# A change to a kernel

A Trainium2 kernel in raw Bass. Each change is traced through the code before it is run; then its result is given, and at the end why.

## The inputs

From the reference program:

~~~python
kernel_name = 'mk_gnn_preln_d1_gnn_r8_b2c915'
_drawn_inputs = setup_inputs
def setup_inputs(seed: int=0):
    np.random.seed(seed)
    _w = jnp.asarray
    def _rec_inputs():
        import jax
        import jax.numpy as jnp
        _gk = jax.random.key(seed)
        x = -0.000202 + 1 * jax.random.normal(jax.random.fold_in(_gk, 1), (6250, 128), jnp.float32)
        src = jax.random.randint(jax.random.fold_in(_gk, 2), (100000,), 0, 6250, jnp.int32)
        dst = jax.random.randint(jax.random.fold_in(_gk, 3), (100000,), 0, 6250, jnp.int32)
        _o = jnp.argsort(dst, stable=True)
        src = src[_o]
        dst = dst[_o]
        edge_attr_128 = 9.41057e-06 + 1 * jax.random.normal(jax.random.fold_in(_gk, 11), (100000, 128), jnp.float32)
        return (x, src, dst, edge_attr_128)
    x, src, dst, edge_attr_128 = _rec_inputs()
    def _L0_gnn_setup():
        import jax, jax.numpy as jnp
        import numpy as np
        ALPHA = 0.2
        N_NODES = 6250
        N_EDGES = 200000
        IN_F = 128
        OUT_F = 128
        key = jax.random.key(seed)
        k1, k2, k3, k4, k5 = jax.random.split(key, 5)
        x = jax.random.normal(k1, (N_NODES, IN_F), dtype=jnp.float32)
        edge = jax.random.randint(k2, (2, N_EDGES), 0, N_NODES, dtype=jnp.int64)
        edge_embed = jax.random.normal(k3, (N_EDGES, OUT_F), dtype=jnp.float32)
        a = jax.random.normal(k4, (OUT_F, IN_F + OUT_F), dtype=jnp.float32) * (1.414 * np.sqrt(2.0 / (OUT_F + IN_F + OUT_F)))
        a_2 = jax.random.normal(k5, (1, OUT_F), dtype=jnp.float32) * (1.414 * np.sqrt(2.0 / (1 + OUT_F)))
        return {'x': x, 'edge': edge, 'edge_embed': edge_embed, 'a': a, 'a_2': a_2}
    _L0_gnn_all = _L0_gnn_setup()
    _L0_gnn_in = {k: v for k, v in _L0_gnn_all.items() if k in ('a', 'a_2')}
    del _L0_gnn_all
    return {'x': x, 'src': src, 'dst': dst, 'edge_attr_128': edge_attr_128, 'L0_gnn_a': _L0_gnn_in['a'], 'L0_gnn_a_2': _L0_gnn_in['a_2']}
def setup_inputs(seed=0):
    import zlib
    import numpy as np
    out = dict(_drawn_inputs(seed))
    spreads = {}
    factors = {}
    for name, (base, spread) in spreads.items():
        noise = np.random.default_rng([zlib.crc32(name.encode()), seed]).standard_normal(out[name].shape)
        drawn = base * np.exp(spread * noise) if base else spread * noise
        out[name] = jnp.asarray(drawn.astype(out[name].dtype))
    for name, factor in factors.items():
        out[name] = (out[name] * factor).astype(out[name].dtype)
    return out
~~~

## The kernel

This version passes the check below. Parts that the changes do not touch are left out, as marked.

~~~python
from contextlib import ExitStack
import numpy as np
import concourse.bass as bass
from concourse import mybir
ALU = mybir.AluOpType
ACT = mybir.ActivationFunctionType
F32 = mybir.dt.float32
BF16 = mybir.dt.bfloat16
I16 = mybir.dt.int16
I32 = mybir.dt.int32
U32 = mybir.dt.uint32
AX_X = mybir.AxisListType.X
ENGINE = mybir.EngineType
P = 128
NODES, EDGES, FEAT = 6250, 100000, 128
EPS = 1e-5
SLOPE = 0.2
TINY = 1e-12
WINDOWS = -(-NODES // P)
BUCKETS = WINDOWS + 1
LAST_ROWS = NODES - (WINDOWS - 1) * P
COLS = EDGES // P
TAIL = EDGES - COLS * P
GT = 8
RG = 7
RT = GT * RG
ROUNDS = -(-(COLS + 1) // RT)
TILES = ROUNDS * RT
GROUPS = ROUNDS * RG
LAST_FULL = COLS - (GROUPS - 1) * GT
CHUNKS = [7, 14, 32, 28, 12, 5]
assert sum(CHUNKS) == GROUPS and RT >= BUCKETS - 1
FIRST_GROUP = [sum(CHUNKS[:c]) for c in range(len(CHUNKS))]
END_GROUP = [sum(CHUNKS[:c + 1]) for c in range(len(CHUNKS))]
NSTEPS = [n + RG for n in CHUNKS]
FIRST_STEP = [sum(NSTEPS[:c]) for c in range(len(CHUNKS))]
STEPS = sum(NSTEPS)
UNITS = STEPS // RG
MAXT = max(CHUNKS) * GT
FULL = len(CHUNKS) - 2
STEP_MASK = (1 << 18) - GT * P
assert STEPS * GT * P <= STEP_MASK and STEPS % RG == 0
SLOTS = 2 * RG
ROW = FEAT + 4
PROB, PLACE = FEAT, FEAT + 1
SPAN = 9
RING = 56
ROWS = 64
SHIFT = 14
EXACT = 1 << 23
NW = 3
FIN_UNITS = -(-WINDOWS // NW)
ADD_LAG = 2
BACKS = RG
PER_BANK = 3
X_PART = 12
LAST_TILES = COLS + 1 - (GROUPS - 1) * GT
NO_CHECK = "the table's entries are clamped on chip"
FETCH = 5
AHEAD = 3
LEAD = RG - 2
PLACE_BUFS = 4
BLOCKS = -(-TILES // P)
PLAN = [
    ("stats",), ("hots", 0), ("dots", 0, 12), ("count", 0), ("dots", 12, 17), ("base", 0), ("dots", 17, WINDOWS), ("nodes",),
    ("feed", 0, 1), ("feed", 1, 5, "hots", 1), ("base", 1), ("feed", 6, 1), ("feed", 7, 6, "self"), ("table", 0),
    ("feed", 13, 7, "hots", 2), ("base", 2), ("feed", 20, 1), ("pairs", 0, 0, 14, 21, 4), ("feed", 29, 4), ("table", 1),
    ("pairs", 1, 0, 21, 33, 4), ("feed", 45, 7, "hots", 3), ("base", 3), ("feed", 52, 1), ("table", 2), ("feed", 53, 12),
    ("pairs", 2, 0, 28, 65, 3), ("feed", 77, 3, "hots", 4), ("base", 4), ("feed", 80, 1), ("table", 3),
    ("pairs", 2, 28, 35, 81, 3), ("pairs", 2, 35, 39, 84, 2), ("feed", 86, 3), ("feed", 89, 3, "hots", 5), ("base", 5),
    ("feed", 92, 1), ("table", 4), ("pairs", 3, 0, 14, 93, 1), ("pairs", 3, 14, 21, 95, 2), ("table", 5),
    ("pairs", 3, 21, 28, 97, 1), ("pairs", 3, 28, 35, 98, 0),
    ("pairs", 4, 0, 19, 98, 0), ("pairs", 5, 0, 12, 98, 0),
]
def ring_slot(g):
    return (g + SHIFT) % RING
def chunk_of(g):
    return max(c for c in range(len(CHUNKS)) if FIRST_GROUP[c] <= g)
def reads_before(g):
    n = 1
    for what, *at in PLAN:
        if what == "feed" and at[2:3] == ["hots"]:
            n += sum(at[0] + j < g for j in range(at[1]))
    return n
def parts_to(c):
    return sum(next((at[1] for what, *at in PLAN if what == "feed" and at[2:] == ["hots", d]), 1) for d in range(c))
def run_feeds(engine, g0, n, feed_group):
    hi = g0 + n - 1
    assert not any(g0 < g <= hi for g in FIRST_GROUP)
    if g0 < RG:
        for g in range(g0, hi):
            feed_group(g, chunk_of(g0))
    elif n > 2:
        with engine.Fori(g0, hi) as g:
            feed_group(g, chunk_of(g0))
    elif n == 2:
        feed_group(g0, chunk_of(g0))
    feed_group(hi, chunk_of(hi + 1))
def share(total, part, parts):
    return range(total * part // parts, total * (part + 1) // parts)
def stretches(c, s0, s1, g0, per):
    whole = (s1 - s0) // RG
    cuts = {0, whole}
    for r in range(whole):
        a, b = s0 + RG * r, s0 + RG * (r + 1)
        ends = b + FETCH > NSTEPS[c] or (c == 0 and a == 0) or c >= FULL
        if ends or any(per and g0 + per * r < g <= g0 + per * (r + 1) for g in [*FIRST_GROUP, GROUPS]):
            cuts |= {r, r + 1}
    cuts = sorted(cuts)
    return list(zip(cuts, cuts[1:])), whole
def run_pairs(engine, c, s0, s1, g0, per, step):
    after = {(j + 1) * RG // per - 1: j for j in range(per)}
    runs, whole = stretches(c, s0, s1, g0, per)
    for lo, hi in runs:
        def body(r):
            for j in range(RG):
                at = FIRST_STEP[c] + s0 + j
                which = s0 + RG * r + j, at % RG, r + at // RG, j < RG - 1
                if j in after:
                    step(c, *which, g0 + per * r + after[j], chunk_of(g0 + per * lo + after[j] + 1))
                else:
                    step(c, *which, None, None)
        if hi - lo == 1:
            body(lo)
        else:
            with engine.Fori(lo, hi) as r:
                body(r)
    left = s1 - s0 - RG * whole
    if left:
        after = {(j + 1) * left // per - 1: j for j in range(per)} if whole == 0 else {}
        for j in range(left):
            at = FIRST_STEP[c] + s0 + RG * whole + j
            which = s0 + RG * whole + j, at % RG, at // RG, j < left - 1
            g = g0 + after[j] if j in after else None
            step(c, *which, g, None if g is None else chunk_of(g + 1))
def dve_hots(c):
    return 6 if c >= FULL else 4
def hot_buffer(k):
    return 2 if k == RG - 1 else k % 2
def gnn_kernel(nc, x, src, edge_attr, a, a_2, out):
    ctx = ExitStack()
    with ctx:
        def sb(name, shape, dt):
            return ctx.enter_context(nc.sbuf_tensor(name, shape, dt))
        def sem(name):
            return ctx.enter_context(nc.semaphore(name))
        ordered = nc.dram_tensor("ordered_rows", [STEPS * GT * P, ROW], F32, kind="Internal").ap()
        self_part = nc.dram_tensor("self_part", [P, WINDOWS * ROW], F32, kind="Internal").ap()
        places = nc.dram_tensor("places", [TILES, P], BF16, kind="Internal").ap()
        feed = sb("feed", [P, SLOTS * GT * ROW], F32)
        back = sb("back", [P, BACKS * GT * ROW], F32)
        acc = sb("acc", [P, (BUCKETS + SPAN - 1) * ROW], F32)
        table = sb("table", [65, STEPS * GT], I32)
        hots = sb("hots", [P, 3 * GT, P], F32)
        place_rows = sb("place_rows", [P, PLACE_BUFS, GT * P], BF16)
        place_hot = sb("place_hot", [P, GT * P], BF16)
        score_parts = sb("score_parts", [P, 3, BUCKETS], BF16)
        score_rest = sb("score_rest", [P, BUCKETS], F32)
        place16 = sb("place16", [P, TILES], I16)
        bucket = sb("bucket", [P, TILES], BF16)
        dest = sb("dest", [P, SLOTS * GT], I32)
        junk = sb("junk", [P, GT, P], BF16)
        chosen = sb("chosen", [P, GT, BUCKETS + 1], F32)
        empty = sb("empty", [P, 1, GT * ROW], F32)
        lanes = sb("lanes", [P, P], BF16)
        node_w = sb("node_w", [P, FEAT], F32)
        A2T = sb("A2T", [P, FEAT], F32)
        A1w = sb("A1w", [P, FEAT], F32)
        ident = sb("ident", [P, P], F32)
        ident_bf = sb("ident_bf", [P, P], BF16)
        below = sb("below", [P, P], BF16)
        ones_bf = sb("ones_bf", [P, P], BF16)
        zeros = sb("zeros", [1, PER_BANK * (FEAT + 1)], BF16)
        lane = sb("lane", [P, 1], F32)
        bucket_no = sb("bucket_no", [P, BUCKETS], F32)
        row_parts = sb("row_parts", [P, GT, BUCKETS], F32)
        bits = sb("bits", [P, 4, GT], I32)
        started = sb("started", [BUCKETS, MAXT + RT], BF16)
        slide = sb("slide", [P, 2 * ROWS], BF16)
        pick = sb("pick", [ROWS, ROWS], BF16)
        earlier = sb("earlier", [ROWS, ROWS], F32)
        every = sb("every", [ROWS, ROWS], F32)
        group_rows = sb("group_rows", [ROWS, BUCKETS], F32)
        more_rows = sb("more_rows", [ROWS, BUCKETS], F32)
        base = sb("base", [ROWS, BUCKETS], F32)
        base_parts = sb("base_parts", [ROWS, 2, 2, BUCKETS], BF16)
        first_tile = sb("first_tile", [BUCKETS, 1], F32)
# ... lines 188 to 202 left out
        psum_set = sb("psum_set", [65, MAXT + RT + GT], I16)
# ... lines 204 to 210 left out
        FIN_SLOTS = -(-2 * WINDOWS * FEAT // (GT * BUCKETS))
        LAST_OVER = max(g for g in range(GROUPS) if ring_slot(g) < FIN_SLOTS)
        a_sb = hots[:, 14:16, :].rearrange("p c f -> p (c f)")
        a2_row = hots[0:1, 16, :]
        ones_row = hots[0:1, 17, :]
        a2_wide = hots[:, 18, :]
        place_bf = hots[:, 0:RG, :].bitcast(BF16).rearrange("p c f -> p (c f)")[:, 0:TILES]
        placeT = hots[:, 20:24, :].bitcast(BF16).rearrange("p c f -> p (c f)")[:, 0:BLOCKS * P]
        stats = feed[:, (SLOTS * GT - 3) * ROW:(SLOTS * GT - 3) * ROW + 6 * WINDOWS]
        psum = ctx.enter_context(nc.psum_tensor("psum", [P, 8 * 512], F32))
        psum_sets = psum[:, 0:6 * 512].rearrange("p (s b f) -> p s b f", s=2, b=3)
        SCORES = 6
        SPARE, FIRST_TILE = 400, 504
        PIECE = 13 * GT
        CONSTS, EDGE_W, NUMBERS, LANES, ZERO = 7, 0, FEAT, 192, 192 + P
        assert FEAT + BUCKETS <= LANES
        assert SPARE >= GT * BUCKETS and SPARE + PIECE <= FIRST_TILE and SPARE + 2 * BUCKETS <= FIRST_TILE and MAXT // GT < ROWS
        def pair_pieces(c):
            npairs = NSTEPS[c] * GT
            return [(lo, min(npairs, lo + PIECE)) for lo in range(0, npairs, PIECE)]
        def pieces_to(c):
            return sum(len(pair_pieces(d)) for d in range(c))
        def bank(b, lo, n, rows=P):
            return psum[0:rows, b * 512 + lo:b * 512 + lo + n]
        names = """a_loaded src_loaded pool_set released landed fed vec hots_made totals_done totals_read rows_known sums_done tiles_done bases_done rank_ready rank_picked rank_summed row_bits dest_done
            place16_done first_done started_done pairs_done table_done place_made placeT_done placeT_copied place_stored
# ... lines 237 to 250 left out
        place_sem = [sem(f"place{k}") for k in range(RG)]
        filled = [sem(f"filled{c}") for c in range(len(CHUNKS))]
        scattered = [sem(f"scattered{k}") for k in range(RG)]
        back_sem = [sem(f"back{k}") for k in range(RG)]
        feed_g = feed[:, :].rearrange("p (g r) -> p g r", r=GT * ROW)
        back_g = back[:, :].rearrange("p (g r) -> p g r", r=GT * ROW)
        edge_cols = edge_attr[0:COLS * P, :].rearrange("(p t) f -> p t f", t=COLS)
# ... lines 258 to 260 left out
        fin_x = ring[:, 0:2 * WINDOWS * FEAT].bitcast(F32).rearrange("p (w f) -> p w f", f=FEAT)
        own_rows = feed[:, 0:WINDOWS * FEAT].rearrange("p (w f) -> p w f", f=FEAT)
        assert WINDOWS * FEAT <= RG * GT * ROW and ROUNDS % 2 == 0
        last_T = hots[:, 0:2 * NW, :].rearrange("p (s k) f -> p s k f", s=2)
        def x_windows(dst):
            whole = x[0:(WINDOWS - 1) * P, :].rearrange("(w p) f -> p w f", p=P)
            parts = [(dst[:, w:w + X_PART, 0:FEAT], whole[:, w:w + X_PART, :]) for w in range(0, WINDOWS - 1, X_PART)]
            return parts + [(dst[0:LAST_ROWS, WINDOWS - 1, 0:FEAT], x[(WINDOWS - 1) * P:NODES, :])]
        PRODUCT, ADD = 32, 64
        LAST_WIN, LAST_OUT = (BUCKETS - 1) * ROW, 5 * 512 + (PER_BANK - 1) * (FEAT + 1)
        def load_values(engine, S, what, n, most):
            _, vals = nc.values_load_multi_w_load_instructions(
                table[what:what + 1, bass.ds(S * GT, n)], engines=[engine],
                min_val=0, max_val=most, skip_runtime_bounds_check_because=NO_CHECK)
            return [nc.s_assert_within(v, 0, most, skip_runtime_bounds_check_because=NO_CHECK) for v in vals]
        LAST = len(CHUNKS) - 1
        FINAL_LOADS = (WINDOWS - 1) // X_PART + 1 + 1
        FULL_STEP = FIRST_STEP[FULL]
        def aparts(c, S):
            return (S - FIRST_STEP[c]) * (GT - dve_hots(c)) + sum(NSTEPS[d] * (GT - dve_hots(d)) for d in range(c))
        def scatters(k, c):
            return GT * -(-(END_GROUP[c] - k) // RG) - (GT - LAST_TILES if c == LAST and k == RG - 1 else 0)
        def row_tags(slot):
            return feed_g[:, bass.ds(slot, 1), :].rearrange("p g (u r) -> p (g u) r", r=ROW)
        FILL_AHEAD, HEAD_FILLS = 8, 2
        fill_chunk = [max(c for c in range(len(CHUNKS)) if FIRST_STEP[c] <= RG * u) for u in range(UNITS)]
        fill_at = {(0, 3): 2, (0, 5): 3, (0, 6): 4, (1, 1): 5, (1, 3): 6, (1, 5): 7, (2, 0): 8, (2, 2): 9, (2, 4): 10}
        assert fill_chunk[HEAD_FILLS] == 1 and list(fill_at.values()) == list(range(HEAD_FILLS, 3 + FILL_AHEAD))
# ... lines 289 to 292 left out
        def _(sp):
            def load(g, slot, k):
                sp.dma_start(row_tags(slot)[:, :, 0:FEAT], edge_cols[:, bass.ds(g * GT, GT), :])\
                  .then_inc(load_sem[k], 16)
            def load_places(g, k):
                rows = places[bass.ds(g * GT, GT), :].rearrange("(a t) p -> a (t p)", a=1)
                sp.dma_start(place_rows[:, bass.ds(g % PLACE_BUFS, 1), :].rearrange("p a n -> p (a n)"),
                             rows.to_broadcast([P, GT * P])).then_inc(place_sem[k], 16)
# ... lines 301 to 308 left out
            def fill(r, c):
                sp.dma_start(ordered_g[bass.ds(r * RG, RG), :, :].rearrange("g p r -> p g r"),
                             empty[:, :, :].to_broadcast([P, RG, GT * ROW])).then_inc(filled[c], 16)
# ... lines 312 to 316 left out
            def announce(r, k):
                sp.wait_ge(load_sem[k], 16 * (r + 1))
                sp.wait_ge(place_sem[k], 16 * (r + 1))
                sp.sem_inc(landed, 1)
            def next_places(r, k):
                sp.wait_ge(place_hot_done, r * RG + k + AHEAD - PLACE_BUFS + 1)
                load_places(r * RG + k + AHEAD, (k + AHEAD) % RG)
# ... lines 324 to 335 left out
            def pass_ahead(r, k):
                r, k = r + (k + LEAD) // RG, (k + LEAD) % RG
                announce(r, k)
                if not isinstance(r, int) or r * RG + k + AHEAD < GROUPS:
                    next_places(r, k)
            def later_round(r):
                for k in range(RG):
                    if not isinstance(r, int):
                        if k == 0:
                            fill(r + FILL_AHEAD, c)
                    elif (r, k) in fill_at:
                        fill(fill_at[r, k], fill_chunk[fill_at[r, k]])
                    elif k == 0 and 3 <= r < UNITS - FILL_AHEAD:
                        fill(r + FILL_AHEAD, fill_chunk[r + FILL_AHEAD])
                    sp.wait_ge(scattered[k], 16 * GT * r)
                    load((r + 1) * RG + k, ((r + 1) % 2) * RG + k, k)
                    pass_ahead(r, k)
            for r in range(1, 3):
                later_round(r)
            for c in [*range(1, len(CHUNKS)), None]:
                rounds = [r for r in range(3, ROUNDS - 2) if (fill_chunk + [None] * FILL_AHEAD)[r + FILL_AHEAD] == c]
                if len(rounds) < 3 or c is None:
                    for r in rounds:
                        later_round(r)
                else:
                    with sp.Fori(rounds[0], rounds[-1] + 1) as r:
                        later_round(r)
# ... lines 363 to 368 left out
            for k in range(RG):
                sp.wait_ge(scattered[k], 16 * GT * r)
                slot = ((r + 1) % 2) * RG + k
                if k < RG - 1:
                    load((r + 1) * RG + k, slot, k)
                else:
                    last = feed_g[:, slot, :].rearrange("p (u r) -> p u r", r=ROW)
                    sp.dma_start(last[:, 0:LAST_FULL, 0:FEAT],
# ... lines 377 to 383 left out
            def start_chunk(c):
                for k in range(RG):
                    sp.wait_ge(scattered[k], 16 * scatters(k, c))
                for S in range(FIRST_STEP[c], FIRST_STEP[c] + FETCH):
                    k = S % RG
                    sp.wait_ge(step_done, S - RG + 1)
                    sp.dma_start(back_g[:, k:k + 1, :], ordered_g[bass.ds(S, 1), :, :].rearrange("g p r -> p g r")).then_inc(back_sem[k], 16)
# ... lines 391 to 395 left out
            for i in range(WINDOWS // RG):
                sp.wait_ge(result_done, RG * (i + 1))
                n = RG if i < WINDOWS // RG - 1 else RG - 1
                sp.dma_start(out_w[:, RG * i:RG * i + n, :], fin_x[:, RG * i:RG * i + n, :]).then_inc(stored, 16)
            sp.dma_start(out[(WINDOWS - 1) * P:NODES, :], fin_x[0:LAST_ROWS, WINDOWS - 1, :]).then_inc(stored, 16)
            sp.wait_ge(stored, 16 * (WINDOWS // RG + 1))
        @block.gpsimd
        def _(pool):
# ... lines 404 to 406 left out
            pool.memset(empty[:, :, :], 0.0).then_inc(pool_set, 1)
            pool.iota(bucket_no[:, :], [[1, BUCKETS]], base=0, channel_multiplier=0,
                      allow_small_or_imprecise_dtypes=True).then_inc(pool_set, 1)
            pool.iota(lane[:, :], [[1, 1]], base=0, channel_multiplier=1,
                      allow_small_or_imprecise_dtypes=True).then_inc(pool_set, 1)
            pool.memset(below[:, :], 1.0).then_inc(pool_set, 1)
# ... lines 413 to 421 left out
            pool.wait_ge(pool_set, 16)
            pool.affine_select(out=below[:, :], in_=below[:, :], compare_op=ALU.is_gt, fill=0.0, base=0,
                               pattern=[[1, P]], channel_multiplier=-1).then_inc(pool_set, 1)
            pool.affine_select(out=slide[:, :], in_=slide[:, :], compare_op=ALU.not_equal, fill=1.0, base=-ROWS,
                               pattern=[[1, 2 * ROWS]], channel_multiplier=0).then_inc(pool_set, 1)
            for m in (ident, ident_bf):
                pool.affine_select(out=m[:, :], in_=m[:, :], compare_op=ALU.not_equal, fill=1.0, base=0,
                                   pattern=[[-1, P]], channel_multiplier=1).then_inc(pool_set, 1)
            pool.iota(pair_no[:, :], [[1, MAXT + RT]], base=0, channel_multiplier=0,
                      allow_small_or_imprecise_dtypes=True).then_inc(pool_set, 1)
            pool.iota(psum_set[:, 0:(MAXT + RT) // (2 * GT) * 2 * GT], [[0, (MAXT + RT) // (2 * GT)], [3 * 512, 2], [0, GT]],
                      base=0, channel_multiplier=0, allow_small_or_imprecise_dtypes=True).then_inc(pool_set, 1)
            pool.iota(psum_set[:, (MAXT + RT) // (2 * GT) * 2 * GT:], [[3 * 512, (GT + (MAXT + RT) % (2 * GT)) // GT], [0, GT]],
                      base=0, channel_multiplier=0, allow_small_or_imprecise_dtypes=True).then_inc(pool_set, 1)
            tags = feed[:, :].rearrange("p (n r) -> p n r", r=ROW)
            pool.memset(tags[:, :, FEAT:ROW], 0.0).then_inc(pool_set, 1)
            pool.iota(lanes[:, :], [[1, P]], base=0, channel_multiplier=0,
                      allow_small_or_imprecise_dtypes=True).then_inc(pool_set, 1)
            pool.memset(pick[:, :], 0.0).then_inc(extra_set, 1)
            pool.memset(earlier[:, :], 1.0).then_inc(extra_set, 1)
            pool.memset(every[:, :], 1.0).then_inc(extra_set, 1)
            pool.wait_ge(extra_set, 3)
            pool.affine_select(out=pick[:, :], in_=pick[:, :], compare_op=ALU.not_equal, fill=1.0, base=0,
                               pattern=[[-1, ROWS]], channel_multiplier=1).then_inc(extra_set, 1)
            pool.affine_select(out=earlier[:, :], in_=earlier[:, :], compare_op=ALU.is_gt, fill=0.0, base=0,
                               pattern=[[1, ROWS]], channel_multiplier=-1).then_inc(extra_set, 1)
            pool.wait_ge(extra_set, 5)
            pool.affine_select(out=pick[:, :], in_=pick[:, :], compare_op=ALU.not_equal, fill=1.0, base=1 - ROWS,
                               pattern=[[0, ROWS]], channel_multiplier=1).then_inc(extra_set, 1)
            def scatter_round(r, parity):
                for k in range(RG):
# ... lines 453 to 461 left out
                    pool.sem_inc(released, 1)
                    for u in range(LAST_TILES if isinstance(r, int) and r == ROUNDS - 1 and k == RG - 1 else GT):
                        n = slot * GT + u
                        if first and u < GT - 1:
# ... lines 466 to 468 left out
                        pool.indirect_dma_start(
                            out=ordered, out_offset=bass.IndirectOffsetOnAxis(ap=dest[:, n:n + 1], axis=0),
                            in_=feed[:, n * ROW:(n + 1) * ROW], in_offset=None,
                        ).then_inc(scattered[k], 16)
            r = 0
            while r < ROUNDS:
# ... lines 475 to 477 left out
                if r % 2 == 0 and run >= 4:
# ... lines 479 to 481 left out
                    r += run // 2 * 2
                else:
                    scatter_round(r, r % 2)
                    r += 1
# ... lines 486 to 491 left out
        def _(act):
# ... lines 493 to 516 left out
            def fill(r):
                act.dma_start(ordered_g[r * RG:(r + 1) * RG, :, :].rearrange("g p r -> p g r"),
                              empty[:, :, :].to_broadcast([P, RG, GT * ROW])).then_inc(filled[fill_chunk[r]], 16)
            for r in range(HEAD_FILLS):
                fill(r)
            def node_relu():
                act.wait_ge(var_done, 1)
                act.activation(rstd[:, :], moments[:, :, 1], ACT.Sqrt, bias=eps_col[:, :]).then_inc(std_done, 1)
                for w in range(WINDOWS):
                    act.activation(acc[:, w * ROW:w * ROW + FEAT], acc[:, w * ROW:w * ROW + FEAT], ACT.Relu,
                                   bias=moments[:, w, 0:1]).then_inc(relu_done, 1)
            def windows_of(n):
                return slice(NW * n, min(WINDOWS, NW * n + NW))
            def save(n):
                at = windows_of(n)
                act.wait_ge(self_done, n + 1)
                act.copy(acc_w[:, at, 0:FEAT], bank(2 + n % 2, 0, (at.stop - at.start) * P).rearrange("p (k f) -> p k f", f=P))\
                   .then_inc(self_copied, 1)
# ... lines 535 to 563 left out
            def feed_group(g, c):
                if not isinstance(g, int) or g > 0:
                    scale_rows(g - 1)
                if isinstance(g, int) and g == GROUPS - 1:
                    scale_rows(g)
                if isinstance(g, int) and (0, g) in fill_at:
                    fill(fill_at[0, g])
            def read_back(S, k):
                act.dma_start(back_g[:, k:k + 1, :],
                              ordered_g[bass.ds(S, 1), :, :].rearrange("g p r -> p g r")).then_inc(back_sem[k], 16)
            def start_chunk(c):
                if 0 < c < LAST - 1:
                    act.wait_ge(step_done, FIRST_STEP[c] - RG + FETCH)
                for q in range(RG):
                    act.wait_ge(scattered[q], 16 * scatters(q, c))
                if c < LAST - 1:
                    for S in range(FIRST_STEP[c], FIRST_STEP[c] + FETCH):
                        read_back(S, S % RG)
            def step(c, s, k, turn):
                S = FIRST_STEP[c] + s
                if not isinstance(S, int) or S >= 2:
                    act.wait_ge(step_done, S - 1)
                if not isinstance(s, int) or s + FETCH < NSTEPS[c]:
                    read_back(S + FETCH, (k + FETCH) % RG)
                act.wait_ge(back_sem[k], 16 * (turn + 1))
                if isinstance(S, int) and S == 0:
                    act.wait_ge(self_saved, 16)
                if not isinstance(S, int) or S > 0:
                    act.wait_ge(act_hot, S)
                tags = back_g[:, k, :].rearrange("p (u r) -> p u r", r=ROW)
                n, mine = dve_hots(c), GT - dve_hots(c)
                for u in range(n, GT):
                    v = u - n
                    act.activation(apart[:, v * P:(v + 1) * P], lanes[:, :], ACT.Abs, bias=tags[:, u, PLACE:PLACE + 1],
                                   scale=-1.0).then_inc(apart_done, 1)
                act.wait_ge(apart_done, aparts(c, S) + mine)
                u0 = hot_buffer(k) * GT
                act.activation(hots[:, u0 + n:u0 + GT, :].rearrange("p u n -> p (u n)"), apart[:, 0:mine * P], ACT.Relu,
                               bias=1.0, scale=-1.0).then_inc(act_hot, 1)
                if c >= FULL and FULL_STEP + ADD_LAG <= S:
                    act.wait_ge(acc_done, S - ADD_LAG + 1)
                    act.copy(psum_sets[:, S % 2, 1:, 0:PER_BANK * (FEAT + 1)],
                             empty[:, 0, 0:2 * PER_BANK * (FEAT + 1)].rearrange("p (b f) -> p b f", b=2)).then_inc(rest_cleared, 1)
            def paired(c, s, k, turn, more, g, of):
                step(c, s, k, turn)
                if g is not None:
                    feed_group(g, of)
            for what, *at in PLAN:
                if what == "stats":
                    node_relu()
                elif what == "feed" and len(at) > 2:
                    for j in range(at[1]):
                        feed_group(at[0] + j, None)
                        for n in share(FIN_UNITS, j, at[1]) if at[2] == "self" else ():
                            self_unit(n)
                elif what == "feed":
                    run_feeds(act, *at[:2], feed_group)
                elif what == "pairs":
                    if at[1] == 0:
                        start_chunk(at[0])
# ... lines 624 to 636 left out
        def _(pe):
# ... lines 638 to 652 left out
            def hots_of(g, u, n):
                return hots_ring[:, bass.ds(ring_slot(g), 1), u * BUCKETS:(u + n) * BUCKETS]
            def totals(c, part, parts, g=None):
                if g is not None:
                    pe.wait_ge(rank_picked, g + 1)
                todo = share(CHUNKS[c], part, parts)
                for n in todo:
                    pe.wait_ge(hots_made, FIRST_GROUP[c] + n + 1)
                    last = pe.matmul(bank(SCORES, 0, GT * BUCKETS, ROWS), slide[:, ROWS - n:2 * ROWS - n],
                                     hots_of(FIRST_GROUP[c] + n, 0, GT).rearrange("p a n -> p (a n)"),
                                     start=n == todo[0], stop=n == todo[-1])
                last.then_inc(totals_done, 1)
            def base_sums(c):
                pe.wait_ge(rows_known, parts_to(c + 1))
                if c == 0:
                    pe.wait_ge(extra_set, 6)
                n = CHUNKS[c]
                pe.matmul(bank(SCORES, SPARE, BUCKETS, n), earlier[0:n, 0:n], group_rows[0:n, :], start=True, stop=True)
                pe.matmul(bank(SCORES, SPARE + BUCKETS, BUCKETS, n), every[0:n, 0:n], group_rows[0:n, :], start=True, stop=True)                  .then_inc(sums_done, 1)
# ... lines 672 to 686 left out
            def table_sums(c):
                pe.wait_ge(bases_done, c + 1)
                pe.matmul(bank(SCORES, FIRST_TILE, 1, BUCKETS), tiles_before[0:1, c % 2, :], ident[0:1, 0:1], start=True, stop=True)\
                  .then_inc(first_done, 1)
                pe.wait_ge(started_done, c + 1)
                for n, (lo, hi) in enumerate(pair_pieces(c)):
                    if n > 0:
                        pe.wait_ge(piece_read, pieces_to(c) + n)
                    pe.matmul(bank(SCORES, SPARE, hi - lo, 65), ones_bf[0:BUCKETS, 0:65], started[:, lo:hi],
                              start=True, stop=True).then_inc(pairs_done, 1)
            def self_product(n):
                pe.wait_ge(selfT_copied, n + 1)
                if n >= 2:
                    pe.wait_ge(self_copied, n - 1)
                for k in range(min(WINDOWS, NW * n + NW) - NW * n):
                    last = pe.matmul(bank(2 + n % 2, k * P, P), last_T[:, n % 2, k, :], A1w[:, :], start=True, stop=True)
                last.then_inc(self_done, 1)
            def self_unit(n):
                if n == 0:
                    pe.wait_ge(relu_done, WINDOWS)
                if n >= 2:
                    pe.wait_ge(selfT_copied, n - 1)
                for k, w in enumerate(range(NW * n, min(WINDOWS, NW * n + NW))):
                    last = pe.transpose(bank(n % 2, k * P, P), acc_w[:, w, 0:FEAT], ident[:, :])
                last.then_inc(selfT_done, 1)
                if n > 0:
                    self_product(n - 1)
                if n == FIN_UNITS - 1:
                    self_product(n)
            def look_up(g):
                pe.wait_ge(place_hot_done, g + 1)
                pe.wait_ge(rank_picked, g + 1)
                if isinstance(g, int):
                    pe.wait_ge(totals_read, reads_before(g))
                for u in range(GT):
                    for part in range(3):
                        last = pe.matmul(bank(SCORES, u * BUCKETS, BUCKETS), place_hot[:, u * P:(u + 1) * P],
                                         score_parts[:, part, :], start=part == 0, stop=part == 2)
                last.then_inc(node_scores, 1)
            def feed_group(g, c, sort=None):
                if not isinstance(g, int) or g < GROUPS - 1:
                    block_ranks(g + 1, c)
                    if sort is not None:
                        totals(*sort, g + 1)
                    look_up(g + 1)
            ahead = []
            def step(c, s, k, turn, more, g, of):
                S = FIRST_STEP[c] + s
                if g is not None and (not isinstance(g, int) or g < GROUPS - 1):
                    block_ranks(g + 1, of)
                outs = ahead.pop() if ahead else load_values(ENGINE.PE, S, PRODUCT, GT, LAST_OUT)
                if not isinstance(S, int) or S >= 2:
                    pe.wait_ge(acc_done, S - 1)
                if isinstance(S, int) and S == 0:
                    pe.wait_ge(rest_zero, 1)
                pe.matmul(psum_sets[:, bass.ds(S % 2, 1), 0, 0:PER_BANK * (FEAT + 1)], zeros[:, 0:P], zeros[:, :],
                          start=True, stop=False, skip_group_check=True)
                for u in range(GT):
                    if u == 0:
                        pe.wait_ge(dve_hot, S + 1)
                        if c >= FULL and S >= FULL_STEP + ADD_LAG:
                            pe.wait_ge(rest_cleared, S - ADD_LAG - FULL_STEP + 1)
                    if u == dve_hots(c):
                        pe.wait_ge(act_hot, S + 1)
                    if u == GT // 2:
                        if more:
                            ahead.append(load_values(ENGINE.PE, S + 1, PRODUCT, GT, LAST_OUT))
                    n = (k * GT + u) * ROW
                    last = pe.matmul(psum[:, bass.ds(outs[u], FEAT + 1)], hots[:, hot_buffer(k) * GT + u, :],
                                     back[:, n:n + FEAT + 1], start=False, stop=u == GT - 1,
                                     skip_group_check=True)
                last.then_inc(step_done, 1)
                if g is not None and (not isinstance(g, int) or g < GROUPS - 1):
                    look_up(g + 1)
            for what, *at in PLAN:
                if what == "hots":
                    totals(at[0], 0, 1)
                elif what == "base":
                    base_sums(at[0])
                elif what == "table":
                    table_sums(at[0])
                elif what == "nodes":
                    block_ranks(0, 0)
                    pe.wait_ge(parts_done, 1)
                    look_up(0)
                elif what == "feed" and at[2:3] == ["hots"]:
                    for j in range(at[1]):
                        feed_group(at[0] + j, chunk_of(at[0] + j + 1), (at[3], j, at[1]))
                elif what == "feed" and at[2:3] == ["self"]:
                    for j in range(at[1]):
                        feed_group(at[0] + j, chunk_of(at[0] + j + 1))
                        for n in share(FIN_UNITS, j, at[1]):
                            self_unit(n)
                elif what == "feed":
                    run_feeds(pe, *at, feed_group)
                elif what == "pairs":
                    if at[1] == 0:
                        pe.wait_ge(table_done, at[0] + 1)
                    run_pairs(pe, *at, step)
            pe.wait_ge(acc_done, STEPS)
            def last_products(n):
                pe.wait_ge(scaledT_copied, n + 1)
                if n >= 2:
                    pe.wait_ge(result_done, NW * (n - 1))
                for k in range(min(WINDOWS, NW * n + NW) - NW * n):
                    last = pe.matmul(bank(2 + n % 2, k * P, P), last_T[:, n % 2, k, :], A2T[:, :], start=True, stop=True)
                last.then_inc(out_ready, 1)
# ... lines 794 to 803 left out
        def _(dve):
            made = [0]
            def done(ins):
                made[0] += 1
                ins.then_inc(vec, 1)
                dve.wait_ge(vec, made[0])
# ... lines 810 to 815 left out
            def make_hots(g, n):
                shape = [P, n * GT, BUCKETS]
                dve.tensor_tensor(hots_ring[:, ring_slot(g):ring_slot(g) + n, :].rearrange("p g (t w) -> p (g t) w", w=BUCKETS),
                                  bank(CONSTS, NUMBERS, BUCKETS).rearrange("p (a w) -> p a w", a=1).to_broadcast(shape),
                                  bucket[:, g * GT:(g + n) * GT].rearrange("p (t a) -> p t a", a=1).to_broadcast(shape),
                                  ALU.is_equal).then_inc(hots_made, n)
            def add_totals(c, part):
                n = parts_to(c) + part + 1
                dve.wait_ge(totals_done, n)
                rows = group_rows if part == 0 else more_rows
                dve.tensor_reduce(rows[:, :], bank(SCORES, 0, GT * BUCKETS, ROWS).rearrange("p (u b) -> p b u", u=GT),
                                  axis=AX_X, op=ALU.add).then_inc(totals_read, 1)
                dve.wait_ge(totals_read, n)
                if part == 0:
                    dve.sem_inc(rows_known, 1)
                else:
                    dve.tensor_tensor(group_rows[:, :], group_rows[:, :], more_rows[:, :], ALU.add).then_inc(rows_known, 1)
            def base_chunk(c):
                n = CHUNKS[c]
                dve.wait_ge(sums_done, c + 1)
                ti, tiles, to, before = (v[0:n, :] for v in (window_tiles_i, window_tiles, tiles_to, tiles_before[:, c % 2, :]))
# ... lines 837 to 841 left out
                dve.wait_ge(tiles_done, c + 1)
                done(dve.scalar_tensor_tensor(out=base[0:n, :], in0=before, scalar=float(P), in1=bank(SCORES, SPARE, BUCKETS, n),
                                              op0=ALU.mult, op1=ALU.add))
                whole, rest = base_parts[0:n, c % 2, 0, :], base_parts[0:n, c % 2, 1, :]
                dve.tensor_copy(whole, base[0:n, :]).then_inc(vec, 1)
                dve.memset(base_parts[:, c % 2, 1, :], float(FIRST_STEP[c] * GT * P)).then_inc(vec, 1)
                made[0] += 2
                dve.wait_ge(vec, made[0])
                dve.tensor_tensor(rest, base[0:n, :], whole, ALU.subtract).then_inc(bases_done, 1)
            def table_chunk(c):
                if c == 0:
# ... lines 853 to 866 left out
                passed = since.rearrange("q (s n) -> q s n", n=GT)
                adds = table[ADD:ADD + 1, s0 * GT:s0 * GT + npairs].rearrange("q (s n) -> q s n", n=GT)
                row, wide = float(ROW), FEAT + 1
                done(dve.tensor_tensor(passed, steps, steps[:, :, 0:1].to_broadcast([65, npairs // GT, GT]), ALU.subtract))
# ... lines 871 to 880 left out
                done(dve.scalar_tensor_tensor(out=wrap, in0=since, scalar=float(wide), in1=wrap, op0=ALU.mult, op1=ALU.add))
                dve.tensor_copy(table[PRODUCT:PRODUCT + 1, s0 * GT:s0 * GT + npairs], wrap[PRODUCT:PRODUCT + 1])\
                   .then_inc(table_done, 1)
                dve.wait_ge(table_done, c + 1)
# ... lines 885 to 903 left out
            def node_dots(lo, hi):
                dve.wait_ge(weights_copied, 4)
                for w in range(lo, hi):
                    dve.wait_ge(relu_done, w + 1)
                    dve.scalar_tensor_tensor(out=node_terms[:, w, :], in0=acc[:, w * ROW:w * ROW + FEAT], scalar=1.0,
                                             in1=node_w[:, :], op0=ALU.mult, op1=ALU.mult,
                                             accum_out=score[:, w:w + 1]).then_inc(dots_done, 1)
            def nodes():
                dve.wait_ge(std_done, 1)
                done(dve.reciprocal(rstd[:, :], rstd[:, :]))
                dve.wait_ge(dots_done, WINDOWS)
                full, rest = score[:, :], score_rest[:, 0:WINDOWS]
                done(dve.tensor_tensor(full, full, rstd[:, :], ALU.mult))
                done(dve.tensor_copy(score_parts[:, 0, 0:WINDOWS], full))
                done(dve.tensor_tensor(rest, full, score_parts[:, 0, 0:WINDOWS], ALU.subtract))
                done(dve.tensor_copy(score_parts[:, 1, 0:WINDOWS], rest))
                done(dve.tensor_tensor(rest, rest, score_parts[:, 1, 0:WINDOWS], ALU.subtract))
                dve.tensor_copy(score_parts[:, 2, 0:WINDOWS], rest).then_inc(parts_done, 1)
# ... lines 922 to 940 left out
            def start_places(g):
                dve.wait_ge(landed, g + 1)
                dve.tensor_scalar(place_hot[:, :], place_rows[:, bass.ds(g % PLACE_BUFS, 1), :].rearrange("p a n -> p (a n)"),
                                  lane[:, :], None, ALU.is_equal).then_inc(place_hot_done, 1)
            def pick_ranks(g):
                dve.wait_ge(rank_ready, g + 1)
                dve.tensor_tensor(row_parts[:, :, :], bank(SCORES, 0, GT * BUCKETS).rearrange("p (t w) -> p t w", w=BUCKETS),
                                  hots_ring[:, bass.ds(ring_slot(g), 1), :].rearrange("p a (t w) -> p (a t) w", w=BUCKETS),
                                  ALU.mult).then_inc(rank_picked, 1)
            def edge_dot(g, u):
                dve.scalar_tensor_tensor(out=junk[:, u, :],
                                         in0=feed[:, bass.ds(((g % SLOTS) * GT + u) * ROW, FEAT)],
                                         scalar=1.0, in1=bank(CONSTS, EDGE_W, FEAT), op0=ALU.mult, op1=ALU.mult,
                                         accum_out=chosen[:, u, BUCKETS:BUCKETS + 1]).then_inc(edge_dots, 1)
            def start_group(g, todo=(), c=None, part=None):
                start_places(g)
                for u in range(GT):
                    if u == GT // 2:
                        for h in todo:
                            make_hots(h, 1)
                        pick_ranks(g)
                    edge_dot(g, u)
                    rank_rows(g, u)
                    if todo and u == GT - 2:
                        add_totals(c, part)
# ... lines 966 to 983 left out
            def feed_group(g, c):
                end_group(g)
                if not isinstance(g, int) or g < GROUPS - 1:
                    start_group(g + 1)
            def feed_and_make(g0, n, c):
                for j in range(n):
                    todo = [FIRST_GROUP[c] + i for i in share(CHUNKS[c], j, n)]
                    end_group(g0 + j)
                    start_group(g0 + j + 1, todo, c, j)
            def add_step(S, first_win, others):
# ... lines 994 to 997 left out
                def wait():
                    dve.wait_ge(step_done, S + 1)
                    if not isinstance(S, int) or S > 0:
                        dve.wait_ge(acc_done, S)
                if others is None:
                    wait()
                    dve.tensor_tensor(sums, sums, new, ALU.add).then_inc(acc_done, 1)
                    return
                with dve.If(others >= PER_BANK * ROW):
                    wait()
# ... lines 1008 to 1013 left out
            def add_back(S):
                if isinstance(S, int) and S >= FULL_STEP:
                    add_step(S, load_values(ENGINE.DVE, S, ADD, 1, LAST_WIN)[0], None)
                else:
                    add_step(S, *load_values(ENGINE.DVE, S, ADD, 2, LAST_WIN))
            def step(c, s, k, turn, more, g, of):
                S = FIRST_STEP[c] + s
                lag = not isinstance(S, int) or S >= ADD_LAG
                if isinstance(S, int) and S == 0:
                    dve.wait_ge(self_saved, 16)
                    dve.memset(psum_sets[:, :, 1:, 0:PER_BANK * (FEAT + 1)], 0.0).then_inc(rest_zero, 1)
                    dve.memset(acc[:, :], 0.0).then_inc(acc_zero, 1)
                    dve.wait_ge(acc_zero, 1)
                if lag:
                    add_back(S - ADD_LAG)
                if g is not None:
                    end_group(g)
                dve.wait_ge(back_sem[k], 16 * (turn + 1))
                n = dve_hots(c)
                shape, u0 = [P, n, P], hot_buffer(k) * GT
                tags = back_g[:, k, :].rearrange("p (u r) -> p u r", r=ROW)
                dve.tensor_tensor(hots[:, u0:u0 + n, :],
                                  bank(CONSTS, LANES, P).rearrange("p (a n) -> p a n", a=1).to_broadcast(shape),
                                  tags[:, 0:n, PLACE:PLACE + 1].to_broadcast(shape),
                                  ALU.is_equal).then_inc(dve_hot, 1)
                if g is not None and (not isinstance(g, int) or g < GROUPS - 1):
                    start_group(g + 1)
            for what, *at in PLAN:
                if what == "hots":
                    dve.wait_ge(consts_done, 3)
                    make_hots(FIRST_GROUP[at[0]], CHUNKS[at[0]])
                elif what == "count":
                    add_totals(at[0], 0)
                elif what == "dots":
                    node_dots(*at)
                elif what == "base":
                    base_chunk(at[0])
                elif what == "table":
                    table_chunk(at[0])
                elif what == "stats":
                    node_stats()
                elif what == "nodes":
# ... lines 1056 to 1058 left out
                    for u in range(GT):
                        edge_dot(0, u)
                        rank_rows(0, u)
                elif what == "feed" and at[2:3] == ["hots"]:
                    feed_and_make(at[0], at[1], at[3])
                elif what == "feed":
                    run_feeds(dve, *at[:2], feed_group)
                elif what == "pairs":
# ... lines 1067 to 1079 left out
            def add_self(n):
                for w in range(NW * n, min(WINDOWS, NW * n + NW)):
                    dve.scalar_tensor_tensor(out=fin_x[:, w, :], in0=own_rows[:, w, :], scalar=kept[:, w:w + 1],
                                             in1=fin_x[:, w, :], op0=ALU.mult, op1=ALU.add).then_inc(self_added, 1)
            def result(n):
                dve.wait_ge(out_ready, n + 1)
                for k, w in enumerate(range(NW * n, min(WINDOWS, NW * n + NW))):
                    if n % 2:
                        dve.wait_ge(pool_added, n // 2 + 1)
                    else:
                        dve.wait_ge(self_added, w - NW * (n // 2) + 1)
                    dve.scalar_tensor_tensor(out=fin_x[:, w, :], in0=bank(2 + n % 2, k * P, P), scalar=inv[:, w:w + 1],
                                             in1=fin_x[:, w, :], op0=ALU.mult, op1=ALU.add).then_inc(result_done, 1)
# ... lines 1093 to 1098 left out
_INS = [("x", F32), ("src", I32), ("edge_attr_128", F32), ("L0_gnn_a", F32), ("L0_gnn_a_2", F32)]
def kernel(x, src, dst, edge_attr_128, L0_gnn_a, L0_gnn_a_2):
# ... lines 1101 to 1105 left out
    for name, dt in _INS:
        arr = np.ascontiguousarray(given[name])
        arrays[f"in_{name}"] = arr
        args.append(nc.dram_tensor(f"in_{name}", arr.shape, dt, kind="ExternalInput").ap())
    args.append(nc.dram_tensor("out_0", (NODES, FEAT), F32, kind="ExternalOutput").ap())
# ... lines 1111 to 1114 left out
~~~

## The check

Each version is built for the chip and then run in the instruction-level simulator with its race detector on. The run must end, and the outputs must be finite and agree with the reference within bounds. A version can fail by a data race, a semaphore race, a deadlock, NaN or inf, wrong values, a read of memory that it has not written, or a refusal by the build. The simulator fills memory that was never written with NaN and refuses most reads of bytes that still belong to an earlier tile.

## Change 1, to the kernel above

~~~diff
--- before.py
+++ after.py
@@ -28,7 +28,7 @@
 TILES = ROUNDS * RT
 GROUPS = ROUNDS * RG
 LAST_FULL = COLS - (GROUPS - 1) * GT
-CHUNKS = [7, 14, 32, 28, 12, 5]
+CHUNKS = [7, 14, 34, 26, 12, 5]
 assert sum(CHUNKS) == GROUPS and RT >= BUCKETS - 1
 FIRST_GROUP = [sum(CHUNKS[:c]) for c in range(len(CHUNKS))]
 END_GROUP = [sum(CHUNKS[:c + 1]) for c in range(len(CHUNKS))]
@@ -65,11 +65,10 @@
     ("stats",), ("hots", 0), ("dots", 0, 12), ("count", 0), ("dots", 12, 17), ("base", 0), ("dots", 17, WINDOWS), ("nodes",),
     ("feed", 0, 1), ("feed", 1, 5, "hots", 1), ("base", 1), ("feed", 6, 1), ("feed", 7, 6, "self"), ("table", 0),
     ("feed", 13, 7, "hots", 2), ("base", 2), ("feed", 20, 1), ("pairs", 0, 0, 14, 21, 4), ("feed", 29, 4), ("table", 1),
-    ("pairs", 1, 0, 21, 33, 4), ("feed", 45, 7, "hots", 3), ("base", 3), ("feed", 52, 1), ("table", 2), ("feed", 53, 12),
-    ("pairs", 2, 0, 28, 65, 3), ("feed", 77, 3, "hots", 4), ("base", 4), ("feed", 80, 1), ("table", 3),
-    ("pairs", 2, 28, 35, 81, 3), ("pairs", 2, 35, 39, 84, 2), ("feed", 86, 3), ("feed", 89, 3, "hots", 5), ("base", 5),
-    ("feed", 92, 1), ("table", 4), ("pairs", 3, 0, 14, 93, 1), ("pairs", 3, 14, 21, 95, 2), ("table", 5),
-    ("pairs", 3, 21, 28, 97, 1), ("pairs", 3, 28, 35, 98, 0),
+    ("pairs", 1, 0, 21, 33, 4), ("feed", 45, 2), ("feed", 47, 7, "hots", 3), ("base", 3), ("feed", 54, 1), ("table", 2), ("feed", 55, 11),
+    ("pairs", 2, 0, 28, 66, 3), ("feed", 78, 2, "hots", 4), ("base", 4), ("feed", 80, 1), ("table", 3),
+    ("pairs", 2, 28, 35, 81, 3), ("pairs", 2, 35, 41, 84, 2), ("feed", 86, 2), ("feed", 88, 3, "hots", 5), ("base", 5),
+    ("table", 4), ("feed", 91, 1), ("table", 5), ("pairs", 3, 0, 14, 92, 1), ("pairs", 3, 14, 28, 94, 2), ("pairs", 3, 28, 33, 98, 0),
     ("pairs", 4, 0, 19, 98, 0), ("pairs", 5, 0, 12, 98, 0),
 ]
 def ring_slot(g):
@@ -134,7 +133,7 @@
             g = g0 + after[j] if j in after else None
             step(c, *which, g, None if g is None else chunk_of(g + 1))
 def dve_hots(c):
-    return 6 if c >= FULL else 4
+    return 6 if c >= FULL - 1 else 4
 def hot_buffer(k):
     return 2 if k == RG - 1 else k % 2
 def gnn_kernel(nc, x, src, edge_attr, a, a_2, out):
~~~

### Trace

1. Diff, in order.
 - `CHUNKS` becomes [7,14,34,26,12,5]. This alters `FIRST_GROUP`, `END_GROUP`, `NSTEPS`, `FIRST_STEP` and `MAXT`, so `started`, `psum_set`, `hots_ring` use and `table` offsets.
 - `PLAN`: feeds, pairs, bases and tables of chunks 2 to 5 are regrouped. "base",5 is now followed directly by "table",4, then "feed",91,1, then "table",5.
 - `dve_hots`: chunk 3 now has 6 one-hots on DVE and 2 on ACT. This touches `hots`, `apart`, `apart_done`, `dve_hot` and `act_hot`.

2. Sizes. 7+14+34+26+12+5 = 98 = `GROUPS`. `FIRST_GROUP` = 0,7,21,55,81,93. `NSTEPS` = 14,21,41,33,19,12, which sum to 140 as before. `FIRST_STEP` = 0,14,35,76,109,128. `MAXT` is 272, and 34 < `ROWS`. `psum_set` is 336 wide: the first iota fills 20*16 = 320 and the second 2*8 = 16, so it is fully written. `started` grows by 32 bytes per partition. The SBUF total cannot be formed from the printed lines, and the visible growth is small.

3. Does the fill schedule still match the chunks? `fill_chunk` takes the largest c with `FIRST_STEP[c] <= 7u`: unit 10 starts at 70 (chunk 2), unit 11 at 77 (chunk 3), unit 16 at 112 (chunk 4), unit 19 at 133 (chunk 5). The list is the same as with 74 in place of 76. Step 76 lies in unit 10 and is counted in `filled[2]`; the wait in `scatter_round` is left out. SP issues the last chunk-3 fill, unit 15, at round 7, k = 0, and group 55 is in round 7 as well. Reaching it needs `place_hot_done` no higher than 53, which does not depend on scattering group 55. No cycle appears.

4. Plan coverage. Feeds 45-46, 47-53, 54, 55-65; pairs 2 from g0 = 66 with 4 rounds of 3 gives 66-77; then 78-79, 80, 81-83, 84-85, 86-87, 88-90, 91; pairs 3 gives 92-93 and 94-97. Every group occurs once. Pairs 2 runs 28+7+6 = 41 steps and pairs 3 runs 14+14+5 = 33. For the six left steps `after` is {2:0, 5:1}. With `per` = 0, the call for 28 to 33 has `whole` = 0 and `after` is empty, with no division by zero. The assertion in `run_feeds` holds for 45-46, 55-65 and 86-87.

5. Is each base known before its first group starts? Group 55 starts in feed 54, after base 3; group 81 in feed 80, after base 4; group 93 at the last step of the first round of pairs 3, after base 5. `stretches` cuts that round because 92 < 93 <= 93. These hold.

6. Ring reuse. Chunk 3 writes groups 55-80 during feeds 47-53, over groups up to 24. Chunk 4 writes 81-92 during feeds 78-79, over 25-36. All those were finished long before. `LAST_OVER` stays 73, and groups 74-97 use slots 32-55, above `fin_x`. Totals parts: `parts_to` takes 7, 2 and 3 from the plan, and `reads_before` counts the same entries, so `totals_read` and `rows_known` agree.

7. Hot split. For chunk 3 `aparts` uses 2 per step, and 4 per step for the chunks before. ACT increments `apart_done` by `GT - n` = 2. At S = 76 the offset is 76*4 = 304, matching 76 steps of four. PE waits `act_hot` at u = 6 through `dve_hots(c)`. The `rest_cleared` code still tests `c >= FULL` on both sides. Chunk 3 begins at k = 76 % 7 = 6, buffer 2, followed by 0; the two-step lag protects each buffer. This part is consistent.

8. Double buffers. Base 5 writes `tiles_before[:, 1]`, last read by table 3, which is earlier. Table 4 reads index 0 and table 5 index 1. `base_parts` index 1 was last used by group 80. These hold on the printed lines.

9. "base",5 then "table",4 on PE. `base_sums(5)` writes `bank(SCORES, SPARE, BUCKETS, n)` and its neighbour, and increments `sums_done`. The next call, `table_sums(4)`, begins `pe.wait_ge(bases_done, c + 1)`, a wait for 5. `bases_done` counts one per `base_chunk`, and base 4 already raised it to 5. So the wait does not cover base 5, whose increment makes it 6.

10. What does PE then write, and what can DVE be reading? PE issues `pe.matmul(bank(SCORES, FIRST_TILE, 1, BUCKETS), tiles_before[0:1, c % 2, :], ...)`, column 504 of bank 6, partitions 0-49. Its operand, index 0, is ready since base 4. Meanwhile `base_chunk(5)` waits `sums_done` 6 and then reads `in1=bank(SCORES, SPARE, BUCKETS, n)`, bank 6, partitions 0-4. Both touch bank 6, quadrant 0. The columns differ, yet the Trainium skill's PSUM page says a TensorE write and a VectorE read of one bank and quadrant collide even at disjoint columns.

11. Does another wait order them? `started_done` stands after the first matmul, so it guards only the pieces. `sums_done` orders PE before DVE only for the sums, not for the later matmul. `base_chunk` and `table_chunk` are partly left out, but DVE work cannot delay a PE matmul that lacks a pending wait.

12. Was the order supplied earlier by something now moved? Before, "feed",92,1 stood between base 5 and table 4. Its `look_up(93)` waits `place_hot_done` 94 and `rank_picked` 94, which DVE increments in `start_group(93)`, after `base_chunk(5)` in its in-order queue. Tables 0 to 3 likewise have a feed between the latest base and themselves. The feed of group 91 now follows table 4, so its `look_up(92)` comes too late.

13. Remaining places. Table 5 follows feed 91, whose `look_up(92)` waits for DVE past `table_chunk(4)`; that access is ordered. The node scores of group 91 stay in columns 0-399 while table 4 uses columns from 400; `start=True` clears bits, not data. `block_ranks(92)` has left-out waits. No endless wait is visible.

14. Weighing. The counts, ring and split close. The fault left is the unordered PE write to bank 6 against the reads of `base_chunk(5)`, since `bases_done >= 5` is stale by then. Values would probably survive in a lucky timing, as the columns differ, so the detector should be the first to object, with a PSUM bank conflict. The doubt is whether it treats disjoint columns of a bank as a conflict.

Verdict before the run: it fails with a data race (chance of passing: 25 in 100).

### Result

The version failed with a data race.

~~~text
PsumBankConflict: PSUM bank conflict (core 0): DVE READ(psum) and the earlier PE WRITE(psum) both use PSUM bank 6, partitions 0-31, and nothing orders them: the earlier instruction is PE instruction #4048 and engine DVE is only synchronized with PE instructions through #4047.
Prior Instruction I-13972 :  PE Matmult wait:S[bases_done]>=5 out=[dt.float32@psum_set+3576:[[4096, 50], [1, 1]]] in=[dt.float32@ident_set:[[128, 1], [1, 1]], dt.float32@tiles_before_set:[[100, 1], [1, 50]]] start_tensor_calc=True stop_tensor_calc=True tile_size=(32, 64) tile_position=(0, 0)  update:S[first_done]++1
Current Instruction I-23778 : DVE TensorScalarPtr wait:S[sums_done]>=6 out=[dt.int32@window_tiles_i_set:[[50, 5], [1, 50]]] in=[dt.float32@psum_set+3522:[[4096, 5], [1, 50]], 127] op0=AluOpType.add reverse0=False op1=AluOpType.bypass reverse1=False apply_transpose=False is_tensor_scalar_addr=False is_scalar_tensor_tensor=False is_tensor_tensor_scan=False negate_second_output=False  update:S[vec]++1
~~~

## Why change 1 failed

Another version passed the same check. Against the failing version:

~~~diff
--- before.py
+++ after.py
@@ -67,8 +67,8 @@
     ("feed", 13, 7, "hots", 2), ("base", 2), ("feed", 20, 1), ("pairs", 0, 0, 14, 21, 4), ("feed", 29, 4), ("table", 1),
     ("pairs", 1, 0, 21, 33, 4), ("feed", 45, 2), ("feed", 47, 7, "hots", 3), ("base", 3), ("feed", 54, 1), ("table", 2), ("feed", 55, 11),
     ("pairs", 2, 0, 28, 66, 3), ("feed", 78, 2, "hots", 4), ("base", 4), ("feed", 80, 1), ("table", 3),
-    ("pairs", 2, 28, 35, 81, 3), ("pairs", 2, 35, 41, 84, 2), ("feed", 86, 2), ("feed", 88, 3, "hots", 5), ("base", 5),
-    ("table", 4), ("feed", 91, 1), ("table", 5), ("pairs", 3, 0, 14, 92, 1), ("pairs", 3, 14, 28, 94, 2), ("pairs", 3, 28, 33, 98, 0),
+    ("pairs", 2, 28, 35, 81, 3), ("pairs", 2, 35, 41, 84, 2), ("feed", 86, 2), ("table", 4), ("feed", 88, 3, "hots", 5), ("base", 5),
+    ("feed", 91, 1), ("table", 5), ("pairs", 3, 0, 14, 92, 1), ("pairs", 3, 14, 28, 94, 2), ("pairs", 3, 28, 33, 98, 0),
     ("pairs", 4, 0, 19, 98, 0), ("pairs", 5, 0, 12, 98, 0),
 ]
 def ring_slot(g):
~~~

The plan puts `("base", 5)` directly before `("table", 4)`. On PE, `base_sums(5)` raises `sums_done` to 6. The next call waits `pe.wait_ge(bases_done, c + 1)`, that is 5, which base 4 already met. PE therefore issues the matmul into `bank(SCORES, FIRST_TILE, 1, BUCKETS)` at 6*512+504 = 3576, on partitions 0-49.

DVE, released by `sums_done` 6, reads the second sum at 6*512+400+50 = 3522 into `window_tiles_i`. That instruction is in the left-out part of `base_chunk`, but the message prints it. `sums_done` orders DVE after the sums only (#4047), not after the matmul (#4048).

The passing kernel had `("feed", 92, 1)` between the two. Its `look_up(93)` waits for `place_hot_done` and `rank_picked` of 94, which DVE raises after `base_chunk(5)`.

The repair moves `("table", 4)` before `("feed", 88, 3, "hots", 5)`. Table 5 then follows `("feed", 91, 1)`, whose `look_up(92)` waits for DVE past base 5. This cures the fault.

The deciding rule is in both the message and the Trainium skill's PSUM page: two engines in one bank and 32-partition quadrant need ordering, even at different columns. On a chip an overlap raises `PSUM_COLLISION` and can corrupt the read; how often the two would overlap is not run.

The trace in hindsight. The forecast was right, by the right cause. Steps 9 to 12 decided it: the stale `bases_done` wait of 5, the bank 6 write, and the missing feed.

Step 14 is false in "Values would probably survive in a lucky timing, as the columns differ": the skill page measures wrong data for colliding readers at disjoint columns too, so differing columns protect nothing.

Step 10 quoted the read at `SPARE`, column 400. The read reported is the neighbouring sum, column 450, whose line is left out.

The result settles step 14's doubt: the checker does object to disjoint columns. Step 8's `base_parts` claim and step 13's `block_ranks(92)` rest partly on left-out lines; the repaired version, which passes, says nothing against them.

To carry over. When a schedule list is reordered, recompute for each stage whether its counting wait still covers the stage now just ahead of it, and check PSUM ordering between engines by bank and quadrant rather than by column.
